# A change to a kernel

A Trainium2 kernel in raw Bass. Each change is traced through the code before it is run; then its result is given, and at the end why.

## The inputs

From the reference program:

~~~python
kernel_name = 'mk_seq_postln_d4_jaxref_r8_9b6edc'
~~~

The reference program's inputs, by name, type and shape:

~~~text
L0_attn_hidden_states: float32 [2, 512, 512]
L0_attn_w_qkv: float32 [768, 512]
L0_attn_b_qkv: float32 [768]
L0_attn_w_dense: float32 [512, 512]
L0_attn_b_dense: float32 [512]
L0_ffn_Wq: float32 [64, 512]
L0_ffn_Wr: float32 [48, 64]
L0_ffn_aux_keys: float32 [128, 64]
L0_ffn_aux_values: float32 [128, 512]
L0_ffn_Wvd: float32 [32, 512]
L0_ffn_Wvu: float32 [512, 32]
L0_ffn_Wu1: float32 [128, 512]
L0_ffn_bu1: float32 [128]
L0_ffn_Wu2: float32 [1, 128]
L0_ffn_bu2: float32 [1]
L0_ffn_gate_w1: float32 []
L0_ffn_gate_bias: float32 []
L0_ffn_log_rel: float32 [128]
L1_attn_Wq: float32 [4096, 512]
L1_attn_Wk: float32 [1024, 512]
L1_attn_Wv: float32 [1024, 512]
L1_attn_Wo: float32 [512, 4096]
L1_ffn_Wg: float32 [1376, 512]
L1_ffn_Wu: float32 [1376, 512]
L1_ffn_Wd: float32 [512, 1376]
L1_ffn_ag: float32 [1376]
L1_ffn_au: float32 [1376]
L1_ffn_ad: float32 [512]
L2_attn_Wq: float32 [512, 512]
L2_attn_bq: float32 [512]
L2_attn_Wk: float32 [512, 512]
L2_attn_bk: float32 [512]
L2_attn_Wv: float32 [512, 512]
L2_attn_bv: float32 [512]
L2_attn_Wo: float32 [512, 512]
L2_attn_bo: float32 [512]
L2_ffn_gate_w: float32 [8, 512]
L2_ffn_base_w: float32 [512, 512]
L2_ffn_base_b: float32 [512]
L2_ffn_lora_A: float32 [8, 16, 512]
L2_ffn_lora_B: float32 [8, 512, 16]
L3_attn_wq: float32 [512, 512]
L3_attn_wk: float32 [512, 128]
L3_attn_wv: float32 [512, 128]
L3_attn_wo: float32 [512, 512]
L3_ffn_w1q: float32 [1376, 128]
L3_ffn_a1: float32 [2, 512]
L3_ffn_b1: float32 [1376, 2]
L3_ffn_w3q: float32 [1376, 128]
L3_ffn_a3: float32 [2, 512]
L3_ffn_b3: float32 [1376, 2]
L3_ffn_w2q: float32 [512, 344]
L3_ffn_a2: float32 [2, 1376]
L3_ffn_b2: float32 [512, 2]
~~~

## The kernel

This version passes the check below. Parts that the changes do not touch are left out, as marked.

~~~python
from contextlib import ExitStack
import numpy as np
import concourse.bass as bass
from concourse import mybir
F32 = mybir.dt.float32
BF16 = mybir.dt.bfloat16
F32R = mybir.dt.float32r
U32 = mybir.dt.uint32
ALU = mybir.AluOpType
ACT = mybir.ActivationFunctionType
AX = mybir.AxisListType
P = 128
NB = 2
T = 512
NT = T // P
D = 512
NC = D // P
EPS = 1e-5
MASKED = -1e30
TAKEN = 1e30
NH, HD = 32, 16
# ... lines 22 to 27 stand in the diff
L1H, L1KV, L1D, GQ = 32, 8, 128, 4
M1 = 11
M3 = 12
class Signal:
    batch = 0
    def __init__(self, sem, name, per=0):
        self.sem, self.name, self.per, self.total = sem, name, per, 0
    def at(self, n):
        return Signal.batch * self.per + n
    def claim(self, n):
        share = Share(self, self.total)
        self.total += n
        return share
class PerBatch:
    def __init__(self, both):
        self.both = both
    def __getitem__(self, key):
        return self.both[(key[0], Signal.batch) + key[1:]]
class Share:
    def __init__(self, whole, before):
        self.whole, self.sem, self.before = whole, whole.sem, before
    def at(self, n):
        return self.before + n
class Steps:
    def __init__(self, eng, sig):
        self.eng, self.sig, self.n = eng, sig, 0
    def done(self, ins):
        self.n += 1
        ins.then_inc(self.sig.sem, 1)
        return self.n
    def wait(self, n=None):
        self.eng.wait_ge(self.sig.sem, self.n if n is None else n)
    def link(self, ins):
        self.done(ins)
        self.wait()
def build(nc, d, out):
    ctx = ExitStack()
# ... lines 65 to 68 left out
    def sb(name, shape, dt=F32, where=None):
        return (where or ctx).enter_context(nc.sbuf_tensor(name, shape, dt))
    with ctx:
# ... lines 72 to 78 left out
        identb = ident_masks_b[:, 0]
        mask_qk = ident_masks_b[:, 1]
        mask_kq = ident_masks_b[:, 2]
        ones = sb("ones", [P, P])
# ... lines 83 to 103 left out
        S_x = [sig("x%d_loaded" % b) for b in range(NB)]
        S_xT = [sig("xT%d_loaded" % b) for b in range(NB)]
# ... lines 106 to 127 left out
        class Tail(Stage):
            def __init__(self, b, y_tile=None, y_done=None, mul=None, add=None, times=1.0,
                         last=False, banks=False, biased=None, after=None, rows=None):
                self.rows, self.eps = rows, EPS if rows is None else EPS / times ** 2
# ... lines 132 to 161 left out
            def slot_free(self, eng, t):
                if t >= 2:
                    eng.wait_ge(self.s_x.sem, self.s_x.at(t - 1))
                elif self.before:
                    eng.wait_ge(self.before.s_x.sem, self.before.s_x.at(NT - 1 + t))
            def mean(self, dve, st, t, y):
                src = S[:, t % 2, :]
                self.slot_free(dve, t)
                if y is not None:
# ... lines 171 to 179 left out
                    if self.rows is not None:
                        row = self.rows[:, NT * self.b + t:NT * self.b + t + 1]
                        st.link(dve.scalar_tensor_tensor(src, y, row, self.XB[:, t, :], ALU.mult, ALU.add))
# ... lines 183 to 266 left out
        KQ = sb("KQ", [P, 48, T], BF16, A16)
# ... lines 268 to 270 left out
        HI = sb("HI", [P, 3, T], BF16, A16)
        MID = sb("MID", [P, 3, T], BF16, A16)
        LOW = sb("LOW", [P, 3, T], BF16, A16)
        REST = sb("REST", [P, 2, T], F32, A16)
        NM = sb("NM", [P, 2, 16], F32, A16)
        NMR = sb("NMR", [P, 16], F32, A16)
        NM3 = sb("NM3", [P, 2, MR * 16], BF16, A16)
        NMT = sb("NMT", [MR * 16, 2, P], BF16, A16)
        RC = sb("RC", [P, NT, 4], F32, A16)
        A16.close()
        r16 = WB[:, 0:4096].rearrange("p (k n) -> p k n", n=T)
        rope_cos, rope_sin = r16[:, 0, :], r16[:, 1, :]
        ROT_A, ROT_B, ROT = r16[:, 2:4, :], r16[:, 4:6, :], r16[:, 6:8, :]
        V_few = WC[:, 2304:3520].rearrange("p (b t n) -> p b t n", b=NB, t=NT)
        V_all = WB[:, 0:4480].rearrange("p (b t n) -> p b t n", b=NB, t=NT)
        AUX = 6
        s16 = {k: sig("a16_" + k) for k in (
            "ones_loaded proj_psum v_psum v_ready pads_ready turned rotated hi_ready rest_ready mid_ready lo_ready "
            "rows0_loaded rows1_loaded rows2_loaded scores_ready max_ready max_step max_parts maxT_psum maxT_ready "
            "max0_loaded max1_loaded scoresT_ready exp_ready probs_ready pv_ready outT_ready out_psum ctx_ready "
            "ctxT_psum ctxT_ready biased").split()}
        class Attention16(Stage):
            def __init__(self, W, Wo, nkv, scale, loaded, cols=None, vbias=None, rope=False, bo=None,
                         bias_loaded=None):
                self.W, self.Wo, self.scale, self.loaded, self.bias_loaded = W, Wo, scale, loaded, bias_loaded
                self.nkv, self.rep, self.wide = nkv, NH // nkv, nkv == NH
                self.cols, self.vbias, self.rope, self.bo = cols, vbias, rope, bo
                self.slots = 24 if self.wide else 32
                self.VA = V_all if self.wide else V_few
                one = [(0, "k", 0), (0, "q", 0), (0, "k", 1), (0, "q", 1), (0, "k", 2), (0, "q", 2), (0, "k", 3),
                       (0, "q", 3)] if self.wide else [(0, "k", 0), (0, "q", 0), (0, "q", 1), (0, "q", 2), (0, "q", 3)]
                self.chunks = one + [(1, kind, i) for _, kind, i in one]
                self.each = len(one)
                self.banks = (0, 1, 2, 3, 4, 5, AUX, 7) if self.wide else (4, AUX, 2, 5, AUX)
                self.begun = 0 if rope else 4 if self.wide else 2
                self.late = {3: 8, 4: 9, 5: 10, 6: 11, 7: 12, 8: 13, 9: 14, 10: 15} if self.wide else \
                    {1: 5, 2: 6, 4: 7, 6: 8, 8: 9}
                self.lag = 1 if self.wide else 3 if rope else 2
                self.out_step = 11 if self.wide else 10
                M, V = len(self.chunks), NB * NT if self.wide else NB
# ... lines 311 to 318 stand in the diff
                    biased=NB * NT if bo is not None else 0)
                self.on = {k: s16[k].claim(n) for k, n in events.items()}
                self.on["taken"] = self.on["turned" if rope else "rest_ready"]
                self.tails = [Tail(b, self.y_tile, banks=True, biased=self.on["biased"] if bo is not None else None)
# ... lines 323 to 331 stand in the diff
                    return self.each * b + 2 * c, self.each * b + 2 * c + 1
                return self.each * b, self.each * b + 1 + c
            def query(self, G, h):
                return (G // 2 % 3 if self.wide else G // 2 % NC) * 8 + G % 2 * 4 + h
            def key(self, G, h):
                return 24 + self.query(G, h) if self.wide else 32 + G
            def bias(self, m, p=slice(0, P)):
                b, kind, i = self.chunks[m]
                n = i if kind == "q" else 4 + i
                return self.cols[p, n:n + 1]
            def bank(self, m):
                return self.banks[m] if m < self.each else AUX
            def project(self, pe, m, c):
                on = self.on
                b, kind, i = self.chunks[m]
                at = P * i + (D if kind == "k" else 0)
                if c == 0 and m >= 6 and self.bank(m) == AUX:
                    pe.wait_ge(*self.aux)
                if c == 0 and m < 8 and self.wide and m in (4, 5):
                    pe.wait_ge(on["v_ready"].sem, on["v_ready"].at(m - 3))
                if c == 0 and m == 7 and self.wide:
                    pe.wait_ge(on["v_ready"].sem, on["v_ready"].at(4))
                if c == 0 and m == 4 and not self.wide:
                    pe.wait_ge(on["taken"].sem, on["taken"].at(2))
                if c == 0 and m == 5 and not self.wide:
                    pe.wait_ge(*self.aux)
                    if self.rope:
                        pe.wait_ge(S_xT[b].sem, 16)
                x = pe.matmul(PS[:, self.bank(m), :], self.W[:, c, at:at + P], XTT[:, b, c, :],
                              start=(c == 0), stop=(c == NC - 1))
                if c == NC - 1:
                    x.then_inc(s16["proj_psum"].sem, 1)
                    if self.bank(m) == AUX:
                        self.aux = on["taken"].sem, on["taken"].at(m + 1)
            def project_v(self, pe, b, t, c):
                on, n = self.on, self.nkv * HD
                at = D + n
                bank = AUX if b else 4 + t if self.wide else 7
                if b and c == 0 and (self.wide or t == 0):
                    pe.wait_ge(*self.aux)
                ps = PS[:, bank, :] if self.wide else PS[:, bank, t * P:(t + 1) * P]
                x = pe.matmul(ps, XTT[:, b, c, t * P:(t + 1) * P], self.W[:, c, at:at + n],
                              start=(c == 0), stop=(c == NC - 1))
                if c == NC - 1 and (self.wide or t == NT - 1):
                    x.then_inc(s16["v_psum"].sem, 1)
                    if bank == AUX:
                        self.aux = on["v_ready"].sem, on["v_ready"].at(NT * b + t + 1 if self.wide else b + 1)
            def scores(self, pe, G, a):
                on, u = self.on, 6 * G + a
                b = 2 * (u % 2)
                if u >= 2:
                    pe.wait_ge(on["max_ready"].sem, on["max_ready"].at(u - 1))
                elif self.wide:
# ... lines 385 to 390 stand in the diff
                    pe.wait_ge(*self.rows(q))
                if a == 3 and G >= 1:
                    pe.wait_ge(on["maxT_ready"].sem, on["maxT_ready"].at(G))
                i, first, last = PASS1[a]
                n = (i + 1) * P
                for j, h in enumerate(range(first, last)):
                    if i == 1:
                        ps = PS[:, b + j // 2, 256 * (j % 2):256 * (j % 2) + n]
                    elif i == 0:
# ... lines 400 to 408 stand in the diff
                pe.wait_ge(on["max_parts"].sem, on["max_parts"].at(G + 1))
                pe.transpose(PS[0:MR * 16, 3, 0:P // 2].bitcast(BF16), NM3[:, G % 2, :], identb[:, :])\
                  .then_inc(s16["maxT_psum"].sem, 1)
            def scoresT(self, pe, s, k):
                on, n = self.on, 10 * s + k
                if n >= 2:
                    pe.wait_ge(on["exp_ready"].sem, on["exp_ready"].at(n - 1))
                elif self.wide:
                    pe.wait_ge(on["taken"].sem, on["taken"].at(n + 5))
                elif n == 0:
                    pe.wait_ge(on["taken"].sem, on["taken"].at(4))
# ... lines 420 to 427 stand in the diff
                elif k < 8:
                    blocks = [(k - 4, 1, 0), (k - 4, 3, 384)]
# ... lines 430 to 437 stand in the diff
                if part == 0 and G == 0:
                    pe.wait_ge(on["pads_ready"].sem, on["pads_ready"].at(2))
                    if self.wide:
                        pe.wait_ge(on["taken"].sem, on["taken"].at(8))
                elif part == 0:
                    pe.wait_ge(on["ctx_ready"].sem, on["ctx_ready"].at(G))
                    if G % 2 == 0:
                        pe.wait_ge(on["ctxT_ready"].sem, on["ctxT_ready"].at(G // 2))
                if part == 0 and G % GROUPS == 0:
                    pe.wait_ge(on["v_ready"].sem, on["v_ready"].at((b + 1) * (NT if self.wide else 1)))
                pe.wait_ge(on["probs_ready"].sem, on["probs_ready"].at(10 * G + (4, 8, 10)[part]))
                for j in ((0,), (1, 3), (2,))[part]:
                    for h in range(4):
                        v = (4 * G + h) % NH // self.rep * 17
                        k, at = ((h, 0), (4 + h, 0), (8 + h // 2, 256 * (h % 2)), (4 + h, 384))[j]
                        x = pe.matmul(PS[32 * h:32 * h + 32, 7, j * P:T], self.VA[:, b, j, v:v + 32],
                                      PB[:, (10 * G + k) % PBS, at:at + T - j * P],
                                      start=(j == 0), stop=(j == 2), tile_position=(0, 32 * h))
                x.then_inc(s16["pv_ready"].sem, 1)
            def back(self, pe, G):
                on = self.on
                pe.wait_ge(on["outT_ready"].sem, on["outT_ready"].at(G + 1))
                for t in range(NT):
                    x = pe.transpose(PS[:, 7, t * P:(t + 1) * P], OT[:, t * P:(t + 1) * P], ident[:, :])
                x.then_inc(s16["out_psum"].sem, 1)
            def ctx_T(self, pe, C, bank):
                on = self.on
                pe.wait_ge(on["ctx_ready"].sem, on["ctx_ready"].at(2 * C + 2))
                for t in range(NT):
                    x = pe.transpose(PS[:, bank, t * P:(t + 1) * P], CTX[:, C % 2, t, :], ident[:, :])
                x.then_inc(s16["ctxT_psum"].sem, 1)
            def out_part(self, pe, b, t, c, bank):
                on = self.on
                pe.wait_ge(on["ctxT_ready"].sem, on["ctxT_ready"].at(NC * b + c + 1))
                return pe.matmul(PS[:, bank, :], XTT[:, b, c, t * P:(t + 1) * P], self.Wo[:, c, :],
                                 start=(c == 0), stop=(c == NC - 1))
            def y_tile(self, pe, t, ps):
                return self.out_part(pe, 1, t, NC - 1, t)
            def aside(self, pe, s, k):
                if self.wide and s == 0 and k < 4:
                    self.project(pe, 7, k)
                first = 1 if self.wide else 6
                if s in self.late and first <= k < first + NC:
                    self.project(pe, self.late[s], k - first)
# ... lines 482 to 577 left out
            def take(self, dve, m):
# ... lines 579 to 582 left out
                if m >= 2:
                    dve.wait_ge(on["lo_ready"].sem, on["lo_ready"].at(m - 1))
                if self.rope:
                    x = dve.tensor_tensor(REST[:, m % 2, :], ROT[:, m % 2, :], HI[:, m % 3, :], ALU.subtract)
                elif self.cols is None:
                    x = dve.tensor_tensor(REST[:, m % 2, :], ps, HI[:, m % 3, :], ALU.subtract)
                else:
                    x = dve.scalar_tensor_tensor(REST[:, m % 2, :], ps, self.bias(m), HI[:, m % 3, :],
                                                 ALU.add, ALU.subtract)
                x.then_inc(s16["rest_ready"].sem, 1)
            def turn(self, dve, m):
# ... lines 594 to 601 left out
                dve.scalar_tensor_tensor(ROT_B[hi, m % 2, :], ps[lo], self.bias(m, lo), rope_sin[lo],
                                         ALU.add, ALU.mult).then_inc(s16["turned"].sem, 1)
            def take_v(self, dve, b, t):
# ... lines 605 to 620 left out
                x.then_inc(s16["v_ready"].sem, 1)
            def maxima(self, dve, G, a):
# ... lines 623 to 637 left out
                x.then_inc(s16["max_ready"].sem, 1)
            def norm(self, dve, st, G):
# ... lines 640 to 646 left out
                dve.tensor_tensor(c, o[:, :, :, 0:HD], RC[:, :, :].unsqueeze(3).to_broadcast([P, NT, 4, HD]),
                                  ALU.mult).then_inc(s16["ctx_ready"].sem, 1)
# ... lines 649 to 712 left out
            def rotate(self, pool, m):
# ... lines 714 to 717 left out
                pool.tensor_tensor(ROT[:, m % 2, :], ROT_A[:, m % 2, :], ROT_B[:, m % 2, :], ALU.add)\
                    .then_inc(s16["rotated"].sem, 1)
            def low(self, pool, m):
                on = self.on
                pool.wait_ge(on["mid_ready"].sem, on["mid_ready"].at(m + 1))
                pool.tensor_tensor(LOW[:, m % 3, :], REST[:, m % 2, :], MID[:, m % 3, :], ALU.subtract)\
                    .then_inc(s16["lo_ready"].sem, 1)
            def split_max(self, pool, G):
# ... lines 726 to 729 left out
                nm, n3 = NM[:, G % 2, :], NM3[:, G % 2, :].rearrange("p (r n) -> p r n", r=MR)
                pool.tensor_copy(n3[:, 0, :], nm).then_inc(s16["max_step"].sem, 1)
                pool.wait_ge(on["max_step"].sem, on["max_step"].at(3 * G + 1))
                pool.tensor_tensor(NMR[:, :], nm, n3[:, 0, :], ALU.subtract).then_inc(s16["max_step"].sem, 1)
                pool.wait_ge(on["max_step"].sem, on["max_step"].at(3 * G + 2))
                pool.tensor_copy(n3[:, 1, :], NMR[:, :]).then_inc(s16["max_step"].sem, 1)
                pool.wait_ge(on["max_step"].sem, on["max_step"].at(3 * G + 3))
                pool.tensor_tensor(n3[:, 2, :], NMR[:, :], n3[:, 1, :], ALU.subtract)\
                    .then_inc(s16["max_parts"].sem, 1)
                pool.wait_ge(on["max_parts"].sem, on["max_parts"].at(G + 1))
            def causal(self, pool, s, k):
# ... lines 741 to 744 left out
                pool.affine_select(blocks, blocks, [[0, count], [1, P]], ALU.is_ge, 0.0, base=0,
                                   channel_multiplier=-1).then_inc(s16["probs_ready"].sem, 1)
            def gpsimd(self, pool):
                on, n, last = self.on, 17 * self.nkv, NB * GROUPS
                va = self.VA.rearrange("p b t n -> p (b t) n")
                pool.memset(va[:, :, n:n + 16], 0.0).then_inc(s16["pads_ready"].sem, 1)
                pool.memset(va[:, :, 0:n].rearrange("p t (h e) -> p t h e", e=17)[:, :, :, HD:HD + 1], 1.0)\
                    .then_inc(s16["pads_ready"].sem, 1)
# ... lines 753 to 771 left out
                for s in range(last):
# ... lines 773 to 787 left out
                    if 2 <= t < 6 and self.bo is not None:
# ... lines 789 to 792 left out
                        pool.tensor_tensor(XBB[:, b, t - 2, :], XBB[:, b, t - 2, :], self.bo, ALU.add)\
                            .then_inc(s16["biased"].sem, 1)
                self.tails[1].gpsimd(pool)
            def high(self, act, m):
# ... lines 797 to 801 left out
                if m >= 3:
                    act.wait_ge(*self.rows(m - 3))
                if self.rope:
                    x = act.copy(HI[:, m % 3, :], ROT[:, m % 2, :])
                elif self.cols is None:
                    x = act.copy(HI[:, m % 3, :], PS[:, self.bank(m), :])
                else:
                    x = act.activation(HI[:, m % 3, :], PS[:, self.bank(m), :], ACT.Identity, bias=self.bias(m))
                x.then_inc(s16["hi_ready"].sem, 1)
            def middle(self, act, m):
                on = self.on
                act.wait_ge(on["rest_ready"].sem, on["rest_ready"].at(m + 1))
                act.copy(MID[:, m % 3, :], REST[:, m % 2, :]).then_inc(s16["mid_ready"].sem, 1)
            def take_max(self, act, G):
                on = self.on
                act.wait_ge(on["maxT_psum"].sem, on["maxT_psum"].at(G + 1))
                if G >= 2:
                    share = on["max%d_loaded" % (G % 2)]
                    act.wait_ge(share.sem, share.at(16 * (G // 2)))
                act.copy(NMT[:, G % 2, :], PS[0:MR * 16, 3, 0:P // 2].bitcast(BF16))\
                   .then_inc(s16["maxT_ready"].sem, 1)
            def exp(self, act, s, k):
# ... lines 824 to 828 left out
                act.activation(PB[:, n % PBS, :], PS[:, 4 + n % 2, :], ACT.Exp, scale=self.scale)\
                   .then_inc(s16["exp_ready"].sem, 1)
            def take_ctx(self, act, C, bank):
# ... lines 832 to 837 left out
                act.copy(XTT[:, b, c, :], PS[:, bank, :]).then_inc(s16["ctxT_ready"].sem, 1)
            def take_out(self, act, G):
                on = self.on
                act.wait_ge(on["pv_ready"].sem, on["pv_ready"].at(3 * G + 3))
                act.copy(OT[:, :], PS[:, 7, :]).then_inc(s16["outT_ready"].sem, 1)
# ... lines 843 to 865 left out
                elif self.wide:
                    self.high(act, 6)
                    self.middle(act, 6)
                for s in range(last):
                    for k in range(10):
                        self.exp(act, s, k)
                        if k == 1 and s >= 3 and s % 2:
                            self.take_ctx(act, (s - 3) // 2, 7)
                        if k == 1 and self.rope and s - 2 in self.late:
                            self.high(act, self.late[s - 2])
                        if k == 1 and not self.rope and s - 1 in self.late:
                            self.middle(act, self.late[s - 1]) if self.wide else self.high(act, self.late[s - 1])
                        if k == 6 and not self.rope and not self.wide and s - 1 in self.late:
                            self.middle(act, self.late[s - 1])
                        if k == 3 and s + 1 < last:
                            self.take_max(act, s + 1)
                        if k == 4 and self.rope and s - 2 in self.late:
                            self.middle(act, self.late[s - 2])
                        if s == 0 and self.wide:
                            if k == 4:
                                self.high(act, 7)
                            if k == 6:
                                self.middle(act, 7)
                        if k == 6 and self.wide and s in self.late:
                            self.high(act, self.late[s])
                        if k == 5 and 0 <= s - self.out_step - 2 < NT:
                            self.tails[0].take(act, s - self.out_step - 2, PS[:, AUX, :])
                        if k == 6 and s:
                            self.take_out(act, s - 1)
                if self.wide:
                    self.tails[0].take(act, NT - 1, PS[:, AUX, :])
                self.take_out(act, last - 1)
                self.take_ctx(act, 2 * NC - 1, AUX)
                for t in range(NT):
                    self.follow_scalar(act, t)
                    self.tails[1].take(act, t, PS[:, self.tails[1].t_bank(t), :])
            def load_max(self, sp, G):
# ... lines 903 to 909 stand in the diff
                b, kind, i = self.chunks[m]
                G = 2 * NC * b + 2 * i
                a = self.query(G, 0) if kind == "q" else self.key(G, 0) if self.wide else 32 + 8 * b
                if self.wide and G >= 6:
# ... lines 914 to 928 stand in the diff
                a = self.query(2 * NC * b + 2 * i, 0) if kind == "q" else \
                    self.key(2 * NC * b + 2 * i, 0) if self.wide else 32 + 8 * b
# ... lines 931 to 941 stand in the diff
                self.load_max(sp, 0)
                if self.rope:
                    self.load_rows(sp, 3)
                self.load_rows(sp, 4)
                if self.wide:
                    self.load_rows(sp, 5)
                for G in range(1, NB * GROUPS):
                    self.load_max(sp, G)
                    if self.wide and G in (2, 3):
                        self.load_rows(sp, 4 + G)
                    if G - self.lag in self.late:
                        self.load_rows(sp, self.late[G - self.lag])
                    if G >= 12:
                        prefetch(sp, G - 12)
        F0 = ExitStack()
        sb("F0_gap", [P, 1024], F32, F0)
        QF = sb("QF", [65, NB, T], F32, F0)
        GEL = sb("GEL", [P, NB, T], F32, F0)
        RKT = sb("RKT", [48, P], F32, F0)
        G = sb("G", [65, 2 * P], F32, F0)
        AVT = sb("AVT", [32, P], F32, F0)
        PT0 = sb("PT0", [P, D], F32, F0)
        MRP = sb("MRP", [P, NB, NT, P], F32, F0)
        M8 = sb("M8", [P, NT, 8], F32, F0)
        EX = sb("EX", [P, NB, NT, P], F32, F0)
        W0T = sb("W0T", [P, NB, T], F32, F0)
        GA = sb("GA", [P, 12, NB * NT], F32, F0)
        F0.close()
        f0 = {k: sig("f0_" + k, n) for k, n in dict(
            q_psum=1, q_ready=1, u_psum=1, gelu_ready=1, rk_psum=1, rk_ready=1, g_psum=1, g_ready=1,
            av_psum=1, av_ready=1, p_psum=1, p_ready=1, r_psum=1, learned_psum=1, logvar_psum=1,
            ones_ready=1, masked_ready=1, exp_ready=1, learned=1, gate_arg=1, gate=1,
            wT_psum=1, wT_ready=1).items()}
        c0 = WC[:, :]
        f0_Wq = c0[:, 0:256].rearrange("p (c n) -> p c n", c=NC)
        f0_Wu1 = c0[:, 256:768].rearrange("p (c n) -> p c n", c=NC)
# ... lines 978 to 985 left out
        class Ffn0(Stage):
            b = 0
            def __init__(self):
                one = Tail(0, self.y_tile, times=2.0, rows=GA[:, 2, :])
                self.tails = [one, Tail(1, self.y_tile, times=2.0, after=one, rows=GA[:, 2, :])]
# ... lines 991 to 1002 left out
            def query(self, pe, b):
                self.products(pe, PS[0:64, 6 + b, :], [(f0_Wq[:, c, :], XTT[:, b, c, :]) for c in range(NC)], "q_psum")
            def uncertain(self, pe, b):
                self.products(pe, PS[:, 6 + b, :], [(f0_Wu1[:, c, :], XTT[:, b, c, :]) for c in range(NC)], "u_psum")
            def begin(self, pe, t):
# ... lines 1008 to 1011 left out
                elif t == 3:
                    pe.wait_ge(f0["rk_ready"].sem, 1)
                    self.query(pe, 0)
# ... lines 1015 to 1019 left out
            def begin_scalar(self, act, t):
# ... lines 1021 to 1033 left out
                elif t == 2:
                    act.wait_ge(f0["p_psum"].sem, 1)
                    act.copy(PT0[:, :], PS[:, 6, :]).then_inc(f0["p_ready"].sem, 1)
                    self.ones(act, 0)
            def ones(self, act, b):
                act.copy(QF[64:65, b, :].rearrange("p (t q) -> p t q", t=NT),
                         ones[64:65, :].unsqueeze(1).to_broadcast([1, NT, P])).then_inc(f0["ones_ready"].sem, 1)
# ... lines 1041 to 1047 left out
            def tensor(self, pe):
# ... lines 1049 to 1054 left out
                self.products(pe, PS[:, 2, 256:256 + NB * NT], [(ones[:, :], LV[:, :])], "logvar_psum")
# ... lines 1056 to 1062 left out
                self.query(pe, 1)
# ... lines 1064 to 1110 left out
            def scalar(self, act):
# ... lines 1112 to 1120 left out
                act.activation(GA[:, 0, 0:1], ones[:, 0:1], ACT.Sigmoid)
                self.take_weights(act, 0)
                self.ones(act, 1)
# ... lines 1124 to 1128 left out
                act.activation(GA[:, 0, 0:1], ones[:, 0:1], ACT.Exp)
# ... lines 1130 to 1200 left out
        s1 = {k: sig("l1_" + k) for k in (
            "a_loaded b_loaded wo_loaded a_hi a_lo b_hi b_lo wo_hi wo_lo proj read rope v_psum v_ready scores negmax "
            "exp recip norm pT_psum pT_hi pT pv oT_hi oT y added sum lower rope_hi v_hi").split()}
# ... lines 1204 to 1211 left out
        class Attention1(Stage):
# ... lines 1213 to 1260 left out
            def scores(self, pe, n, i):
# ... lines 1262 to 1269 left out
                if i < 3:
                    rows, keys = slice((2 - i) * P, (3 - i) * P), slice(0, w)
                    pe.matmul(ps, qH[:, n % 3, rows], kH[:, u % 2, keys], start=True, stop=False)
                    pe.matmul(ps, qH[:, n % 3, rows], kL[:, u % 2, keys], start=False, stop=False)
                    pe.matmul(ps, qL[:, n % 3, rows], kH[:, u % 2, keys], start=False, stop=False)
                else:
                    pe.matmul(ps, qF[:, n % 3, :], kF[:, u % 2, :], start=True, stop=False)
                pe.matmul(ps[:, w - P:w], identb[:, :], mask_qk[:, :], start=False, stop=True)\
# ... lines 1278 to 1357 left out
            def rope(self, dve, p):
# ... lines 1359 to 1361 left out
                if p >= 2:
                    dve.wait_ge(s1["sum"].sem, p - 1)
# ... lines 1364 to 1374 left out
            def rope_low(self, eng, p):
                x, hi, lo = self.high_part(p)
                eng.wait_ge(s1["rope_hi"].sem, p + 1)
                eng.tensor_tensor(lo, x, hi.bitcast(F32), ALU.subtract).then_inc(s1["rope"].sem, 1)
# ... lines 1379 to 1480 left out
            def rope_high(self, act, p):
                x, hi, _ = self.high_part(p)
                act.wait_ge(s1["sum"].sem, p + 1)
# ... lines 1484 to 1552 left out
            def sum(self, pool, p):
                u, j = divmod(p, 5)
                pool.wait_ge(s1["read"].sem, p + 1)
                if j == 0:
                    if u >= 2:
                        pool.wait_ge(s1["scores"].sem, 16 * (u - 1))
                    out, upper = kF[:, u % 2, :], slice(0, T)
                else:
                    n = GQ * u + j - 1
                    if n >= 3:
                        pool.wait_ge(s1["scores"].sem, 4 * (n - 2))
                    out, upper = qF[:, n % 3, :], slice(P, T)
                a, b = RA[:, p % 3, :], RB[:, p % 2, :]
                x = pool.tensor_tensor(out, a[:, 0:P], b[:, 0:P], ALU.add)
                if j == 0:
                    x.then_inc(s1["lower"].sem, 1)
                    pool.wait_ge(s1["lower"].sem, u + 1)
                pool.tensor_tensor(a[:, upper], a[:, upper], b[:, upper], ALU.add).then_inc(s1["sum"].sem, 1)
# ... lines 1571 to 1583 left out
            def gpsimd(self, pool):
                for p in range(3):
                    self.sum(pool, p)
                self.rope_low(pool, 2)
                for n in range(GQ * NU):
# ... lines 1589 to 1600 left out
                    if ahead < 5 * NU:
                        self.sum(pool, ahead)
                    if n == 0:
                        self.x_low(pool, 1)
                    if h == 1 and u + 1 < NU:
                        self.sum(pool, 5 * u + 5)
# ... lines 1607 to 1630 left out
            def first(self, sp):
# ... lines 1632 to 1661 left out
        M = NB * M1
        class Ffn1(Stage):
            b = 0
            def __init__(self):
                one = Tail(0, y_done=(f1["down"], M1), mul=AD)
                self.tails = [one, Tail(1, y_done=(f1["down"], M), mul=AD, after=one)]
            def gate_up(self, pe, m):
# ... lines 1669 to 1673 left out
                for kind, (w, x) in enumerate(((high, XH2), (high, XL2), (low, XH2))):
                    if kind == 2:
                        pe.wait_ge(f1["w_lo"].sem, m + 1)
                    for bank, a in ((m % 2, 0), (2 + m % 2, 512)):
                        for c in range(NC):
                            if m % M1 == 0 and kind == 0 and not a:
                                pe.wait_ge(f1["x_hi"].sem, NC * b + c + 1)
                            if m % M1 == 0 and kind == 1 and not a:
                                pe.wait_ge(f1["x_lo"].sem, NC * b + c + 1)
                            ins = pe.matmul(PS[:, bank, :], w[:, a + c * P:a + (c + 1) * P], x[b][c],
                                            start=(kind == 0 and c == 0), stop=(kind == 2 and c == NC - 1))
                ins.then_inc(f1["gu_psum"].sem, 1)
            def down(self, pe, m):
                high, low = WHs[m][:, 1024:1536], WLs[m][:, 1024:1536]
                pe.wait_ge(f1["h_lo"].sem, m + 1)
                for t in range(NT):
                    if m == M1:
                        pe.wait_ge(self.tails[0].s_t.sem, self.tails[0].s_t.at(t + 1))
                    rows = slice(t * P, (t + 1) * P)
                    for i, (h, w) in enumerate(((HH, high), (HL, high), (HH, low))):
                        x = pe.matmul(PS[:, 4 + t, :], h[:, m % 2, rows], w,
                                      start=(m % M1 == 0 and i == 0), stop=(m % M1 == M1 - 1 and i == 2))
                x.then_inc(f1["down"].sem, 1)
            def tensor(self, pe):
                for m in range(1, M):
# ... lines 1699 to 1709 left out
                self.down(pe, M - 1)
                pe.wait_ge(f1["h"].sem, M)
# ... lines 1712 to 1723 left out
            def scalar(self, act):
                self.high(act, 1)
                act.wait_ge(f1["scales_loaded"].sem, 32)
                for m in range(M):
# ... lines 1728 to 1739 left out
                    if m + 2 < M:
# ... lines 1741 to 1766 left out
            def vector(self, dve, st):
                dve.wait_ge(f1["scales_loaded"].sem, 32)
                one = self.tails[0]
                for m in range(M):
# ... lines 1771 to 1784 left out
            def gpsimd(self, pool):
                for m in range(1, M):
# ... lines 1787 to 1797 left out
            def sync(self, sp):
# ... lines 1799 to 1804 left out
                for m in range(RING, M):
# ... lines 1806 to 1827 left out
        class Ffn2(Stage):
# ... lines 1829 to 1888 left out
            def vector(self, dve, st):
# ... lines 1890 to 1915 left out
                for b in range(NB):
                    rows = slice(b * NT, (b + 1) * NT)
                    dve.tensor_tensor(LO[:, b].rearrange("p t (e r) -> p t e r", e=8),
                                      self.low()[:, rows, 0:P].rearrange("p t (e r) -> p t e r", e=8),
                                      WF[:, 0, rows, :].unsqueeze(3).to_broadcast([P, NT, 8, 16]), ALU.mult)\
# ... lines 1921 to 1951 left out
        class Ffn3(Stage):
# ... lines 1953 to 1956 left out
            def y_tile(self, pe, b, t):
# ... lines 1958 to 1960 left out
                rows = slice(t * P, (t + 1) * P)
                for k in range(3):
# ... lines 1963 to 1966 left out
                    for i, (h, w) in enumerate(((HSH, W2H), (HSH, W2L), (HSL, W2H))):
                        pe.matmul(PS[:, 4 + t % 2, :], h[:, k, rows], w[:, k, :], start=(k == 0 and i == 0), stop=False)
# ... lines 1969 to 2163 left out
        def load0(eng):
            eng.wait_ge(S_w0.sem, 16)
            eng.wait_ge(S_xT[0].sem, 16)
        def bias0(eng):
            eng.wait_ge(S_w0o.sem, 16 * 3)
        def load2(eng):
            eng.wait_ge(S_w2.sem, 16 * 4)
        def bias2(eng):
            eng.wait_ge(S_b2.sem, 16 * 2)
        def load3(eng):
            eng.wait_ge(S_w3.sem, 16 * 3)
        def prefetch0(sp, k):
            if k == 0:
                sp.dma_start(WC[:, 0:2293], d["f0_w"]).then_inc(S_f0.sem, 16)
                sp.wait_ge(a0.on["rest_ready"].sem, a0.on["rest_ready"].at(NB * 5))
                a1.first(sp)
# ... lines 2180 to 2225 left out
        def _(dve):
            dve.memset(ones[:, :], 1.0).then_inc(start.sem, 1)
# ... lines 2228 to 2261 left out
            until(a0)
            sp.dma_start(TAB[:, :, :], d["c_rope1"]).then_inc(s1_tab.sem, 16)
            a1.sync(sp)
            sp.wait_ge(s1["v_psum"].sem, NU)
            sp.wait_ge(s1["a_lo"].sem, NG)
            f1s[0].load(sp, 0)
            sp.wait_ge(s1["b_lo"].sem, NG)
            f1s[0].load(sp, 1)
            until(a1)
            f1s[0].sync(sp)
            until(f1s[0])
            a2.sync(sp, prefetch2)
            until(f2s[-1])
            a3.sync(sp, prefetch3)
            until(a3)
            sp.dma_start(B2[:, :], d["f3_b2"]).then_inc(f3_a2_loaded.sem, 16)
            sp.dma_start(A2[:, :, :], d["f3_a2"]).then_inc(f3_a2_loaded.sem, 16)
            f3s[0].store(sp)
            sp.wait_ge(S_store.sem, 16 * NB * NT)
def chunked(w):
    k = w.shape[0] // P
    return np.ascontiguousarray(w.reshape(k, P, -1).transpose(1, 0, 2))
def heads(w, n, width):
    return w.reshape(n, width, *w.shape[1:])
def tables():
    f = np.float32
    c = {}
    eye = np.eye(P, dtype=f)
    q, k = np.arange(P)[:, None], np.arange(P)[None, :]
    m = np.where(k > q, f(MASKED), f(0))
    c["c_ident_masks"] = np.stack([eye, m, m.T], 1)
    c["c_iota8"] = np.tile(np.arange(8, dtype=f), (P, 1))
    pos = np.arange(T, dtype=f)
    inv = (1.0 / 1000000.0 ** (np.arange(0, HD, 2, dtype=f) / f(HD))).astype(f)
    fr = np.outer(pos, inv).astype(f)
    cos, sin = np.cos(fr), np.sin(fr)
# ... lines 2298 to 2303 stand in the diff
    smooth = (1024 / wl - 1.0) / (4.0 - 1.0)
    smoothed = (1.0 - smooth) / 8.0 * inv + smooth * inv
    medium = (wl <= 1024 / 1.0) & (wl >= 1024 / 4.0)
    inv = np.where(medium, smoothed, scaled).astype(f)
    fr = (pos[:, None] * inv[None, :]).astype(f).T
    cos, sin = np.cos(fr).astype(np.float64), np.sin(fr).astype(np.float64)
    both = np.concatenate([cos, cos], 0)
    swap = np.concatenate([sin, -sin], 0)
    sc = 128.0 ** -0.25
    c["c_rope1"] = np.ascontiguousarray(np.stack([both * sc, swap * sc], 1)).astype(f)
    return c
def layout(i):
    f = np.float32
    a = {}
    x = i["L0_attn_hidden_states"]
    a["x"] = np.ascontiguousarray(x.reshape(NB, NT, P, D).transpose(0, 2, 1, 3))
    a["xT"] = np.ascontiguousarray(x.transpose(0, 2, 1).reshape(NB, NC, P, T).transpose(0, 2, 1, 3))
    def by_dim(w):
        w = w.reshape(-1, 8, HD, *w.shape[1:])
        return np.swapaxes(w, 1, 2).reshape(-1, *w.shape[3:])
    def joined(q, k, v):
        return chunked(np.ascontiguousarray(np.concatenate([by_dim(q), by_dim(k), v]).T)).reshape(P, -1)
    def columns(q, k):
        return by_dim(np.concatenate([q, k])).reshape(-1, P).T
    def split0(w):
        w = w.reshape(8, 6, HD, *w.shape[1:])
        r = w.shape[3:]
        return w[:, 0:4].reshape(512, *r), w[:, 4].reshape(128, *r), w[:, 5].reshape(128, *r)
    a["w0qkv"] = joined(*split0(i["L0_attn_w_qkv"]))
    q, k, v = split0(i["L0_attn_b_qkv"])
    a["c_bcols"] = np.concatenate([columns(q, k), columns(i["L2_attn_bq"], i["L2_attn_bk"])], 1)
    a["b0v"] = v
    a["w0o"] = chunked(i["L0_attn_w_dense"].T).reshape(P, -1)
    a["b0o"] = i["L0_attn_b_dense"]
    def col(n, w):
        r = np.zeros((P, w[0].size), f)
# ... lines 2340 to 2343 left out
    a["f0_w"] = np.concatenate([
# ... lines 2345 to 2349 left out
        bc(i["L0_ffn_gate_w1"]), bc(i["L0_ffn_gate_bias"])], 1).astype(f, copy=False)
# ... lines 2351 to 2353 left out
    for name, w in (("w1a", np.concatenate([q[:, 0:L1D], k, v], 1)), ("w1b", q[:, L1D:])):
        w = w.transpose(0, 2, 1).reshape(L1KV, NC, P, 3 * L1D)
        a[name] = np.ascontiguousarray(w.transpose(0, 2, 1, 3)).reshape(L1KV, P, -1)
    w = i["L1_attn_Wo"].T.reshape(L1KV, GQ, L1D, D)
    a["w1o"] = np.ascontiguousarray(w.transpose(0, 2, 1, 3)).reshape(L1KV, P, -1)
    pad = M1 * P - 1376
    def rows(w):
        return np.concatenate([w, np.zeros((pad,) + w.shape[1:], f)])
    gu = [rows(i[n]).reshape(M1, P, NC, P).transpose(0, 3, 2, 1).reshape(M1, P, 512)
          for n in ("L1_ffn_Wg", "L1_ffn_Wu")]
    dn = rows(np.ascontiguousarray(i["L1_ffn_Wd"].T)).reshape(M1, P, D)
    a["f1_w"] = np.ascontiguousarray(np.concatenate(gu + [dn], 2))
    a["f1_agu"] = np.ascontiguousarray(np.stack([rows(i["L1_ffn_ag"]).reshape(M1, P).T,
                                                 rows(i["L1_ffn_au"]).reshape(M1, P).T], 1))
# ... lines 2368 to 2376 left out
    def inter(w, axis=0):
# ... lines 2378 to 2380 left out
        w = np.concatenate([w, np.zeros((n, 40) + w.shape[2:], f)], 1)
        return np.moveaxis(w.reshape(n * 384, *w.shape[2:]), 0, axis)
    z = np.zeros((2, 1376), f)
    def thrice(w):
        r = np.zeros((3, 32) + w.shape[1:], f)
# ... lines 2386 to 2388 left out
    a["f3_w"] = np.concatenate([
        np.ascontiguousarray(inter(i["L3_ffn_w1q"]).T), np.ascontiguousarray(inter(i["L3_ffn_w3q"]).T),
# ... lines 2391 to 2393 left out
    a2 = np.zeros((P, 12, 32), f)
    a2[:, :, 0:2] = chunked(inter(i["L3_ffn_a2"].T))
    a["f3_a2"] = a2
    b2 = np.zeros((4, 32, D), f)
    b2[:, 0:2] = i["L3_ffn_b2"].T
    a["f3_b2"] = b2.reshape(P, D)
    return {k: np.ascontiguousarray(v) for k, v in a.items()}
def kernel(**inputs):
# ... lines 2402 to 2405 left out
    d = {k: nc.dram_tensor(k, v.shape, mybir.dt.from_np(v.dtype), kind="ExternalInput").ap()
         for k, v in arrays.items()}
    out = nc.dram_tensor("out", (NB, P, NT, D), F32, kind="ExternalOutput").ap()
# ... lines 2409 to 2411 left out
    return np.ascontiguousarray(y.transpose(0, 2, 1, 3)).reshape(NB, T, D)
~~~

## The check

Each version is built for the chip and then run in the instruction-level simulator with its race detector on. The run must end, and the outputs must be finite and agree with the reference within bounds. A version can fail by a data race, a semaphore race, a deadlock, NaN or inf, wrong values, a read of memory that it has not written, or a refusal by the build. The simulator fills memory that was never written with NaN and refuses most reads of bytes that still belong to an earlier tile.

## Change 1, to the kernel above

~~~diff
--- before.py
+++ after.py
@@ -22,6 +22,10 @@
 GROUPS = 8
 SR = 6 * HD
 MR = 3
+PR16 = MR + SR
+WIDE = 5
+CR = -(-P // WIDE)
+KR = PR16 + CR
 SCOLS = 1280
 PBS = 14
 PASS1 = ((3, 0, 2), (0, 0, 4), (3, 2, 4), (2, 0, 2), (2, 2, 4), (1, 0, 4))
@@ -311,8 +315,8 @@
                 events = dict(
                     ones_loaded=16, proj_psum=M, v_psum=V, v_ready=V,
                     pads_ready=2, turned=M if rope else 0, rotated=M if rope else 0, hi_ready=M, rest_ready=M,
-                    mid_ready=M, lo_ready=M, rows0_loaded=96 * len(range(0, M, 3)),
-                    rows1_loaded=96 * len(range(1, M, 3)), rows2_loaded=96 * len(range(2, M, 3)),
+                    mid_ready=M, lo_ready=M, rows0_loaded=self.row_count(0, M), rows1_loaded=self.row_count(1, M),
+                    rows2_loaded=self.row_count(2, M),
                     scores_ready=96, max_ready=96, max_step=48, max_parts=16, maxT_psum=16, maxT_ready=16,
                     max0_loaded=128, max1_loaded=128, scoresT_ready=160, exp_ready=160, probs_ready=160, pv_ready=48,
                     outT_ready=16, out_psum=16, ctx_ready=16, ctxT_psum=8, ctxT_ready=8,
@@ -323,9 +327,14 @@
                               for b in range(NB)]
                 self.b = 0
                 self.aux = None
+            def fresh(self, m):
+                b, kind, i = self.chunks[m]
+                return NC * b + i < 3 if self.wide else b == 0 or kind == "k"
+            def row_count(self, first, end):
+                return sum(16 * (6 + (self.chunks[m][1] == "q") + self.fresh(m)) for m in range(first, end, 3))
             def rows(self, m):
                 share = self.on["rows%d_loaded" % (m % 3)]
-                return share.sem, share.at(96 * (m // 3 + 1))
+                return share.sem, share.at(self.row_count(m % 3, m + 1))
             def row_chunks(self, G):
                 b, c = divmod(G // 2, NC)
                 if self.wide:
@@ -385,6 +394,8 @@
                     pe.wait_ge(on["taken"].sem, on["taken"].at(2 * u + 2))
                 else:
                     pe.wait_ge(on["taken"].sem, on["taken"].at(u + 2))
+                if u == 0:
+                    pe.wait_ge(on["ones_loaded"].sem, on["ones_loaded"].at(16))
                 if a == 0 and G % 2 == 0:
                     k, q = self.row_chunks(G)
                     pe.wait_ge(*self.rows(k))
@@ -400,9 +411,11 @@
                         ps = PS[:, b, P * j:P * j + n]
                     else:
                         ps = PS[:, b + j, 0:n]
-                    pe.matmul(ps, KQ[0:SR, self.query(G, h), i * P:(i + 1) * P],
-                              KQ[0:SR, self.key(G, h), 0:n], start=True, stop=False)
-                    x = pe.matmul(ps[:, n - P:n], identb[:, :], mask_qk[:, :], start=False, stop=True)
+                    if i:
+                        pe.matmul(ps[:, 0:n - P], KQ[0:PR16, self.query(G, h), i * P:(i + 1) * P],
+                                  KQ[0:PR16, self.key(G, h), 0:n - P], start=True, stop=True)
+                    x = pe.matmul(ps[:, n - P:n], KQ[0:KR, self.query(G, h), i * P:(i + 1) * P],
+                                  KQ[0:KR, self.key(G, h), n - P:n], start=True, stop=True)
                 x.then_inc(s16["scores_ready"].sem, 1)
             def max_T(self, pe, G):
                 on = self.on
@@ -420,8 +433,6 @@
                 if k == 0:
                     share = on["max%d_loaded" % (s % 2)]
                     pe.wait_ge(share.sem, share.at(16 * (s // 2 + 1)))
-                if n == 0:
-                    pe.wait_ge(on["ones_loaded"].sem, on["ones_loaded"].at(16))
                 ps = PS[:, 4 + n % 2, :]
                 if k < 4:
                     blocks = [(k, 0, 0)]
@@ -430,8 +441,8 @@
                 else:
                     blocks = [(2 * (k - 8), 2, 0), (2 * (k - 8) + 1, 2, 256)]
                 for h, j, at in blocks:
-                    x = pe.matmul(ps[:, at:at + T - j * P], KQ[0:SR + MR, self.key(s, h), j * P:(j + 1) * P],
-                                  KQ[0:SR + MR, self.query(s, h), j * P:T], start=True, stop=True)
+                    x = pe.matmul(ps[:, at:at + T - j * P], KQ[0:PR16, self.key(s, h), j * P:(j + 1) * P],
+                                  KQ[0:PR16, self.query(s, h), j * P:T], start=True, stop=True)
                 x.then_inc(s16["scoresT_ready"].sem, 1)
             def pv(self, pe, G, part):
                 on, b = self.on, G // GROUPS
@@ -903,7 +914,7 @@
                 on = self.on
                 sp.wait_ge(on["maxT_ready"].sem, on["maxT_ready"].at(G + 1))
                 a = self.query(G, 0)
-                sp.dma_start(KQ[SR:SR + MR, a:a + 4, :], NMT[:, G % 2, :])\
+                sp.dma_start(KQ[0:MR, a:a + 4, :], NMT[:, G % 2, :])\
                   .then_inc(s16["max%d_loaded" % (G % 2)].sem, 16)
             def load_rows(self, sp, m):
                 on = self.on
@@ -914,15 +925,19 @@
                     sp.wait_ge(on["scoresT_ready"].sem, on["scoresT_ready"].at(10 * (G - 4)))
                 elif b and kind == "q":
                     sp.wait_ge(on["scoresT_ready"].sem, on["scoresT_ready"].at(10 * (G - 6)))
+                rows = s16["rows%d_loaded" % (m % 3)]
                 if m >= 2:
                     self.high_rows(sp, m)
-                rows = s16["rows%d_loaded" % (m % 3)]
+                if kind == "q":
+                    sp.dma_start(KQ[0:MR, a:a + 8, :].bitcast(F32), d["c_zero"]).then_inc(rows.sem, 16)
+                if self.fresh(m):
+                    sp.dma_start(KQ[PR16:KR, a:a + 8, :].bitcast(F32), d["c_causal_" + kind]).then_inc(rows.sem, 16)
                 sp.wait_ge(on["mid_ready"].sem, on["mid_ready"].at(m + 1))
                 for r in (4, 5) if kind == "q" else (1, 5):
-                    sp.dma_start(KQ[r:SR:6, a:a + 8, :], MID[:, m % 3, :]).then_inc(rows.sem, 16)
+                    sp.dma_start(KQ[MR + r:PR16:6, a:a + 8, :], MID[:, m % 3, :]).then_inc(rows.sem, 16)
                 sp.wait_ge(on["lo_ready"].sem, on["lo_ready"].at(m + 1))
                 r = 3 if kind == "q" else 0
-                sp.dma_start(KQ[r:SR:6, a:a + 8, :], LOW[:, m % 3, :]).then_inc(rows.sem, 16)
+                sp.dma_start(KQ[MR + r:PR16:6, a:a + 8, :], LOW[:, m % 3, :]).then_inc(rows.sem, 16)
             def high_rows(self, eng, m):
                 on = self.on
                 b, kind, i = self.chunks[m]
@@ -931,11 +946,11 @@
                 rows = s16["rows%d_loaded" % (m % 3)]
                 eng.wait_ge(on["hi_ready"].sem, on["hi_ready"].at(m + 1))
                 for r in (0, 1, 2) if kind == "q" else (2, 3, 4):
-                    eng.dma_start(KQ[r:SR:6, a:a + 8, :], HI[:, m % 3, :]).then_inc(rows.sem, 16)
+                    eng.dma_start(KQ[MR + r:PR16:6, a:a + 8, :], HI[:, m % 3, :]).then_inc(rows.sem, 16)
             def sync(self, sp, prefetch):
                 on = self.on
                 n = 24 if self.wide else 16
-                ones = KQ[SR:SR + MR, self.slots:self.slots + n, :].bitcast(F32)
+                ones = KQ[0:MR, self.slots:self.slots + n, :].bitcast(F32)
                 sp.dma_start(ones, d["c_ones"][:, 0:n * T // 2]).then_inc(s16["ones_loaded"].sem, 16)
                 for m in range(3 if self.rope else 4):
                     self.load_rows(sp, m)
@@ -2298,6 +2313,14 @@
     rows = lambda a, b: np.repeat(np.concatenate([a, b], 1).T, 8, axis=0)
     c["c_rope0"] = np.concatenate([rows(cos, cos), rows(sin, -sin)], 1).astype(f)
     c["c_ones"] = np.full((MR, 24 * T // 2), 0x3F803F80, np.uint32).view(f)
+    c["c_zero"] = np.zeros((MR, 8 * T // 2), f)
+    row, at = np.arange(CR)[:, None], np.arange(P)[None, :]
+    step = 25 * (at % WIDE - WIDE // 2)
+    causal_q = np.where(at // WIDE == row, np.exp2(-step.astype(f)), f(0))
+    causal_k = np.where(at // WIDE == row, -np.exp2(step.astype(f)), np.where(at // WIDE > row, f(-2.0 ** 75), f(0)))
+    for name, w in (("c_causal_q", causal_q), ("c_causal_k", causal_k)):
+        top = (np.tile(w.astype(f), (1, 8 * T // P)).view(np.uint32) >> 16).astype(np.uint16)
+        c[name] = np.ascontiguousarray(top).view(f)
     inv = (1.0 / 500000.0 ** (np.arange(0, L1D, 2, dtype=f) / L1D)).astype(f)
     wl = 2.0 * np.pi / inv
     scaled = np.where(wl > 1024 / 1.0, inv / 8.0, inv)
~~~

### Trace

1. Hunks in order.
 - Constants: PR16 = 3+96 = 99, WIDE = 5, CR = 26, KR = 125.
 - Event totals for `rows0..2_loaded`, with new `fresh`, `row_count` and `rows`.
 - `scores` gains the `ones_loaded` wait at u == 0 and replaces score plus identity-mask accumulation by one or two closed matmuls.
 - `scoresT` loses that wait and reads KQ[0:99].
 - `load_max` and the ones DMA move from partitions 96:99 to 0:3. The data rows move from 0:96 to 3:99.
 - `load_rows` gains a zero DMA (query chunks) and a causal DMA (fresh chunks).
 - `tables` gains c_zero, c_causal_q and c_causal_k.

2. Partition layout. `KQ[MR + r:PR16:6, ...]` with r = 0 gives 3, 9, ..., 93, which is 16 partitions. With r = 5 it gives 8, ..., 98, also 16. The six residues tile 3..98 exactly, and the source is still 128 x 512 = 16 x 8 x 512. Query residues are high 0,1,2, mid 4,5, low 3; key residues are high 2,3,4, mid 1,5, low 0. All six are written for both. KR = 125 stays within 128, and both matmul forms start at partition 0.

3. DMA shapes. `KQ[0:MR, a:a+8, :].bitcast(F32)` is 3 x 8 x 256, against c_zero at 3 x 2048. The causal destination is 26 x 8 x 256. The host tiles 26 x 128 by 8*512/128 = 32 to 26 x 4096 uint16, viewed as 26 x 2048 float. Element counts agree, and the dtype matches, so no cast is asked of the sync queue. A pair such as (nonzero, 0) is an fp32 subnormal pattern, but a copy moves bytes.

4. Semaphore counts. Per chunk there are 3 high + 2 mid + 1 low = 6 DMAs, plus one for q, plus one if fresh. That equals `16 * (6 + (q) + fresh)`. `row_count(m % 3, m + 1)` for m = 4 sums chunks 1 and 4; for m = 0 it sums only 0. The claim `row_count(k, M)` covers the stage. `self.chunks` and `self.wide` are set before `events`, so the methods can run there.

5. Can chunk m+3 feed a wait meant for m? The zero and causal DMAs for m >= 2 follow `self.high_rows(sp, m)`, which waits `hi_ready` at m+1. `high` does `act.wait_ge(*self.rows(m - 3))` first. So for m >= 3 every increment of m-3 has landed. Chunks 0, 1 and 2 each start a different semaphore, with no predecessor in the stage. Between stages, chunk 0's causal DMA is issued early, but after `until(...)`, whose body is left out. By then f1 or f2, which consume attention output, are the stages being awaited. No mixing appears in the printed lines.

6. Who writes the causal rows of every slot? In the wide form, query slots are `(G // 2 % 3) * 8` and keys are 24 more. Chunks with NC*b+i = 0, 1, 2 fill all three positions for both kinds. Chunk (0,q,3) reuses slots 0..7, whose partitions 99:125 nothing else writes. In the narrow form, four query chunks of b = 0 fill 0..31, and keys go to 32 and 40, both fresh. PE waits `rows(k)` and `rows(q)` at a == 0 and even G, and those totals include the causal DMA. Every byte read by KQ[0:125] has a writer.

7. Rows 0:3 in pass 1. Keys must be written there, since the query multiplies them. The ones DMA covers 24..47 or 32..47, and `if u == 0` waits for it before the first matmul; later PE reads, `scoresT` included, follow. Queries must hold zero. The first trip, G = 0, has slots 0..7 zeroed through `rows(q)`. `load_max(0)` then overwrites only slots 0..3 after `maxT_ready`, which follows pass 1 of group 0. Group 1 reads 4..7, still zero. Can the zeroing hit live max rows? Wide, chunk G = 6: the wait is scoresT 10*(6-4) = 20, so groups 0 and 1 have finished. Narrow, b = 1, G = 8: 10*(8-6) = 20, the same. Last wide chunk, G = 14: wait 100, groups 8 and 9 done. These waits stand before the new DMA in `load_rows`. `load_max` of the new group needs its pass 1, hence `rows(q)` complete, so the two DMAs writing rows 0:3 are ordered by full counts, not by queue order. The Trainium skill's DMA page demands exactly that semaphore completion.

8. Early arena writes. Chunk 0 (a key) now writes partitions 99:125 of its slots before `mid_ready`. The ones DMA already covered those columns at partitions 0:3 straight after the same `until`; a different partition range deserves its own check, but the left-out allocations prevent a complete one. The tensors shown start at partition 0, and the stage before has been awaited by sp. Chunk 1's zeroing comes only after chunk 0's `lo_ready`, which has drawn in ScalarE, VectorE and GpSimd.

9. PSUM groups. For i = 3, n = 512: the first matmul fills columns 0:384 and closes; the second fills 384:512 with `start=True`. The Trainium skill's PSUM page says such a start clears written bits, not data, over the bank. Nothing accumulates afterwards, so 0:384 survives. For i = 1 with two heads per bank, four closed groups use disjoint columns. For i = 0 only the diagonal matmul runs, and columns 0:0 are never formed. Both matmuls span the full row range, and PE is in order. `scores_ready` rides on the last one.

10. Mask arithmetic. For query q only row q//5 is nonzero, 2^-step(q), step in {-50,-25,0,25,50}. Key in the same five: -2^(step(k)-step(q)), so k > q gives at most -2^25, k == q gives -1, k < q gives about -2^-25 or smaller in size. Key in a later five: -2^75 * 2^-step(q), between -2^25 and -2^125. An earlier five gives 0. The extreme, 4.3e37, is finite in fp32, and each power is exact in bf16. Row 25 covers positions 125..127.

11. Does the -1 on the diagonal damage values? It only affects the maximum, lowering it by at most 1. `scoresT` reads KQ[0:99], without causal rows, and `causal` zeroes future keys with affine_select. The V ones column carries the denominator, so a common shift cancels in the quotient. exp grows by at most e^scale. `maxima` is partly left out, but its input stays finite and masked entries are far below plausible scores.

12. Deadlock: no new wait sits on sp. The PE wait on ones depends on the first DMA in `sync`. What is new in `high`'s larger row count comes only from DMAs issued by `load_rows`, whose extra transfers precede its mid and low ones. No cycle forms.

13. Weighing: no certain fault was found. The riskiest new access is the zero DMA into query rows 0:3 of a reused slot; it is closed by `sp.wait_ge(on["scoresT_ready"].sem, ...at(10 * (G - 4)))` and its narrow twin at G - 6. Residual risk is an early causal write racing a previous stage, or a hidden use of the old row layout. The forecast is a pass.

Verdict before the run: it passes the check (chance of passing: 84 in 100).

### Result

The version passed the check. It also gave the right result on a Trainium2 chip.

## Why change 1 passed

A near version failed with a semaphore race:

~~~text
SemaphoreRace: SP (I-23784) increments semaphore 136:a16_rows0_loaded from 576 to 592 and is not ordered after Activation (I-14731)'s wait for it >= 576, which can be met by SP (I-23761) (incremented it to 480), Activation (I-14712) (incremented it to 496), Activation (I-14713) (incremented it to 512), Activation (I-14714) (incremented it to 528), SP (I-23763) (incremented it to 544), SP (I-23764) (incremented it to 560), SP (I-23766) (incremented it to 576) and also by Activation (I-14712) (incremented it to 496), Activation (I-14713) (incremented it to 512), Activation (I-14714) (incremented it to 528), SP (I-23763) (incremented it to 544), SP (I-23764) (incremented it to 560), SP (I-23766 [cut]
~~~

From that version to this one:

~~~diff
--- before.py
+++ after.py
@@ -927,10 +927,10 @@
                     sp.wait_ge(on["scoresT_ready"].sem, on["scoresT_ready"].at(10 * (G - 6)))
                 rows = s16["rows%d_loaded" % (m % 3)]
+                if m >= 2:
+                    self.high_rows(sp, m)
                 if kind == "q":
                     sp.dma_start(KQ[0:MR, a:a + 8, :].bitcast(F32), d["c_zero"]).then_inc(rows.sem, 16)
                 if self.fresh(m):
                     sp.dma_start(KQ[PR16:KR, a:a + 8, :].bitcast(F32), d["c_causal_" + kind]).then_inc(rows.sem, 16)
-                if m >= 2:
-                    self.high_rows(sp, m)
                 sp.wait_ge(on["mid_ready"].sem, on["mid_ready"].at(m + 1))
                 for r in (4, 5) if kind == "q" else (1, 5):
~~~

The easiest place to break is the shared count in `rows0_loaded`. Before overwriting `HI[:, m % 3, :]`, ScalarE runs `act.wait_ge(*self.rows(m - 3))`. Chunk m increments that same semaphore, so its increments must be ordered after that wait or after the increments that it counts.

In the passing order, `high_rows` comes first for m >= 2. It waits for `hi_ready` at m+1, which ScalarE's copy into `HI` increments only after its own wait. The zero and causal DMAs follow.

The near version issued them before `high_rows`, behind no such wait. Its numbers fit. The first, narrow stage claims 16 * (7+8+7+7) = 464 on `rows0_loaded`. Chunk 0 of the next stage, a fresh key, adds 7 * 16 = 112, giving 576. SP's increment from 576 to 592 is then likely chunk 3's `c_zero` DMA, against the wait in `high(act, 3)`.

The deciding rule lies behind the message: an increment that a wait did not count must be ordered after that wait or after the increments that the wait counted. The Trainium skill's DMA page gives the physical form: two DMAs in flight on one semaphore can let a wait pass before the earlier data has landed. On the chip the near version was not run.

The trace in hindsight. The forecast was right. Step 5 decided it: it asked whether chunk m+3 can feed a wait meant for m, and closed that with `high_rows` before the new DMAs and `act.wait_ge(*self.rows(m - 3))`. Step 13 ranks the zero DMA's overwrite of max rows as riskiest, while the near run broke on the count that step 5 closed. Steps 5 and 8 rest partly on the left-out body of `until` and on left-out allocations, and step 11 on left-out parts of `maxima`. The pass in the simulator settles the early causal write and the old-layout doubt for the check, and the chip run gave the right result.

To carry over. When a change adds DMAs that increment a semaphore reused in a ring of chunks, check that each new increment is issued behind something that follows the earlier chunk's full-count wait or the increments that wait counts, not merely that the totals agree.
